# A change to a kernel

A Trainium2 kernel in raw Bass. Each change is traced through the code before it is run; then its result is given, and at the end why.

## The inputs

The reference program's inputs, by name, type and shape:

~~~text
L0_attn_x: float32 [8, 512, 128]
L0_attn_time_maa_x: float32 [1, 1, 128]
L0_attn_time_maa: float32 [4, 1, 1, 128]
L0_attn_time_maa_w1: float32 [128, 128]
L0_attn_time_maa_w2: float32 [4, 128, 32]
L0_attn_time_decay: float32 [1, 1, 128]
L0_attn_time_decay_w1: float32 [64, 128]
L0_attn_time_decay_w2: float32 [128, 64]
L0_attn_time_aaaaa: float32 [1, 1, 128]
L0_attn_time_aaa_w1: float32 [16, 128]
L0_attn_time_aaa_w2: float32 [128, 16]
L0_attn_time_kkk_w1: float32 [16, 128]
L0_attn_time_kkk_w2: float32 [128, 16]
L0_attn_gate_w1: float32 [128, 128]
L0_attn_gate_w2: float32 [128, 128]
L0_attn_time_misc_a: float32 [1, 1, 128]
L0_attn_ma_w1: float32 [16, 128]
L0_attn_ma_w2: float32 [128, 16]
L0_attn_time_misc_k: float32 [1, 1, 128]
L0_attn_mk_w1: float32 [16, 128]
L0_attn_mk_w2: float32 [128, 16]
L0_attn_receptance: float32 [128, 128]
L0_attn_key_w: float32 [128, 128]
L0_attn_value: float32 [128, 128]
L0_attn_output: float32 [128, 128]
L0_attn_ln_w: float32 [128]
L0_attn_ln_b: float32 [128]
L0_attn_time_faaaa: float32 [128]
L0_ffn_Wr: float32 [48, 128]
L0_ffn_W1: float32 [48, 4, 128, 128]
L0_ffn_b1: float32 [48, 4, 128]
L0_ffn_W2: float32 [48, 4, 128, 32]
L0_ffn_b2: float32 [48, 4, 32]
L1_attn_Wq: float32 [256, 128]
L1_attn_Wk: float32 [256, 128]
L1_attn_Wv: float32 [128, 128]
L1_attn_Wo: float32 [128, 128]
L1_ffn_Wg: float32 [128, 8]
L1_ffn_W1: float32 [8, 128, 512]
L1_ffn_b1: float32 [8, 512]
L1_ffn_W2: float32 [8, 512, 128]
L1_ffn_b2: float32 [8, 128]
L2_attn_qkv_w: float32 [128, 384]
L2_attn_qkv_b: float32 [384]
L2_attn_out_w: float32 [128, 128]
L2_attn_out_b: float32 [128]
L2_attn_g_attn: float32 [128]
L2_attn_b_attn: float32 [128]
L2_attn_g1: float32 [128]
L2_attn_b1: float32 [128]
L2_attn_g2: float32 [128]
L2_attn_b2: float32 [128]
L2_attn_w_ctx: float32 [128, 128]
L2_attn_w_x: float32 [128, 128]
L2_attn_b_inl: float32 [128]
L2_attn_ff_w1: float32 [128, 512]
L2_attn_ff_b1: float32 [512]
L2_attn_ff_w2: float32 [512, 128]
L2_attn_ff_b2: float32 [128]
L2_ffn_w1_w: float32 [512, 128]
L2_ffn_w1_s: float32 [512]
L2_ffn_w2_w: float32 [512, 128]
L2_ffn_w2_s: float32 [512]
L2_ffn_h1_w: float32 [512, 512]
L2_ffn_h1_s: float32 [512]
L2_ffn_h2_w: float32 [512, 512]
L2_ffn_h2_s: float32 [512]
L2_ffn_w3_w: float32 [128, 512]
L2_ffn_w3_s: float32 [128]
L3_attn_W_in: float32 [128, 812]
L3_attn_W_out: float32 [256, 128]
L3_attn_dt_bias: float32 [4]
L3_attn_B_bias: float32 [4, 128]
L3_attn_C_bias: float32 [4, 128]
L3_attn_B_norm_w: float32 [128]
L3_attn_C_norm_w: float32 [128]
L3_attn_D: float32 [4]
L3_ffn_Wq: float32 [128, 128]
L3_ffn_Wk: float32 [128, 128]
L3_ffn_Wv: float32 [128, 128]
L3_ffn_Wo: float32 [128, 128]
L3_ffn_Wff: float32 [128, 128]
~~~

## The kernel

This version passes the check below. Parts that the changes do not touch are left out, as marked.

~~~python
from contextlib import ExitStack
import numpy as np
import concourse.bass as bass
from concourse import mybir
F32 = mybir.dt.float32
BF16 = mybir.dt.bfloat16
U32 = mybir.dt.uint32
I32 = mybir.dt.int32
ALU = mybir.AluOpType
ACT = mybir.ActivationFunctionType
AX = mybir.AxisListType
B, T, C = 8, 512, 128
# ... lines 13 to 16 left out
LANES = 2
def sems(nc, ctx, tag, names, lanes=1):
    made = {n: [nc.alloc_semaphore(f"{tag}_{n}{a}") for a in range(lanes)] for n in names.split()}
    ctx.callback(clear, nc, [s for lane in made.values() for s in lane])
    return made if lanes > 1 else {n: s[0] for n, s in made.items()}
# ... lines 22 to 24 left out
def norm_phase(nc, K, layer, src="X", dst="XN", gain=None, shift=None):
    X, XN, cst = K[src], K[dst], K["cst"]
    L = 4
    with ExitStack() as ctx:
        S = sems(nc, ctx, f"n{layer}", "mean cent sq var std rstd gained xn", L)
        ps = ctx.enter_context(nc.psum_tensor(f"n{layer}_ps", [128, 2 * L, T], F32))
# ... lines 31 to 57 left out
                    if gain is None:
                        v.tensor_tensor(XN[:, bass.ds((n + a) * T, T)], xc[:, a, :], sq[:, a, :],
                                        ALU.mult).then_inc(S["xn"][a], 1)
                        continue
                    v.scalar_tensor_tensor(out=xc[:, a, :], in0=xc[:, a, :], scalar=gain, in1=sq[:, a, :],
                                           op0=ALU.mult, op1=ALU.mult).then_inc(S["gained"][a], 1)
                    v.wait_ge(S["gained"][a], i + 1)
                    v.tensor_scalar(XN[:, bass.ds((n + a) * T, T)], xc[:, a, :], shift, None,
                                    ALU.add).then_inc(S["xn"][a], 1)
        @block.scalar
        def _(act):
            with act.Fori(0, B // L) as i:
                n = i * L
                for a in range(L):
                    act.wait_ge(S["cent"][a], i + 1)
                    act.wait_ge(S["xn"][a], i)
                    act.activation(sq[:, a, :], xc[:, a, :], ACT.Square).then_inc(S["sq"][a], 1)
                for a in range(L):
                    act.wait_ge(S["var"][a], i + 1)
                    act.activation(sq[:, a, :], ps[:, L + a, :], ACT.Ln,
                                   bias=cst("eps")).then_inc(S["std"][a], 1)
                for a in range(L):
                    act.wait_ge(S["std"][a], i + 1)
                    act.activation(sq[:, a, :], sq[:, a, :], ACT.Exp, scale=-0.5).then_inc(S["rstd"][a], 1)
M = T // 2
PAIRQ = 16
KK, PP, BB, KV, RR, VV, BON, GG, YV = 0, 2, 3, 5, 7, 9, 11, 13, 15
# ... lines 85 to 114 stand in the diff
                    v.wait_ge(S["xf"][a], i)
                    v.tensor_tensor(xp[:, a, M:T], x[:, 0], x[:, 1], ALU.subtract)
                    v.tensor_tensor(xp[:, a, 1:M], x[:, 1, 0:M - 1], x[:, 0, 1:M], ALU.subtract)
                    v.tensor_scalar(xp[:, a, 0:1], XN[:, bass.ds((i * LANES + a) * T, 1)], -1.0, None,
                                    ALU.mult).then_inc(S["diff"][a], 1)
                    v.wait_ge(S["diff"][a], i + 1)
# ... lines 121 to 237 stand in the diff
                    last.then_inc(S["delta"][a], 1)
                for a in range(LANES):
                    pe.wait_ge(S["xf"][a], i + 1)
                    pe.matmul(ps[:, a, 0, :], W("receptance"), xf[:, a, 0, :], start=True, stop=True)
                    pe.matmul(ps[:, a, 1, :], W("gate_w1"), xf[:, a, 0, :], start=True, stop=True)
                    pe.matmul(ps[0:64, a, 2, :], W("kkk_mk_w1"), xf[:, a, 2, :], start=True, stop=True)
                    pe.matmul(ps[:, a, 3, :], W("decay_aaa_ma_w1"), xf[:, a, 1, :],
# ... lines 245 to 263 stand in the diff
                    pe.wait_ge(S["a"][a], i + 1)
# ... lines 265 to 326 stand in the diff
    cst, Xt, Acc, IDX, WGT = K["cst"], K["Xt"], K["Acc"], K["IDX"], K["WGT"]
    w1d, w2d, b1d, b2d = K["A"]["e_w1"], K["A"]["e_w2"], K["A"]["e_b1"], K["A"]["e_b2"]
    Qd, Yd = K["Qd"], K["Yd"]
    H, N = 16, 8
    Qh = Qd.rearrange("q b (h n) t -> q (b h) n t", n=N)
    CP = 32
    IT = M // CP // LANES
    USED = VV + 2
    EL = E // IT
    EG = 3
    with ExitStack() as ctx:
        S = sems(nc, ctx, "rs", "loaded steps stored", LANES)
        zeroed = sems(nc, ctx, "rs", "zeroed")["zeroed"]
        chain = sems(nc, ctx, "rsc", "chain")["chain"]
        land = ctx.enter_context(nc.sbuf_tensor("rs_land", [128, LANES, USED, N, CP], F32))
        st = ctx.enter_context(nc.sbuf_tensor("rs_st", [128, 2, N, N], F32))
        sa = ctx.enter_context(nc.sbuf_tensor("rs_sa", [128, 2, N], F32))
        parts = ctx.enter_context(nc.sbuf_tensor("rs_parts", [128, 7, N, N], F32))
        yp = ctx.enter_context(nc.sbuf_tensor("rs_yp", [128, 2, N, N], F32))
        y = ctx.enter_context(nc.sbuf_tensor("rs_y", [128, LANES, N, 2, CP], F32))
        X = sems(nc, ctx, "ex", "w xg idx fetched tps xgt hps h yps y added", EL)
        biases = sems(nc, ctx, "exb", "biases")["biases"]
        tps = ctx.enter_context(nc.psum_tensor("ex_tps", [128, 2, T], F32))
        hps = ctx.enter_context(nc.psum_tensor("ex_hps", [128, EG, S4, CAP], F32))
        yps = ctx.enter_context(nc.psum_tensor("ex_yps", [128, 2, 512], F32))
        w1 = ctx.enter_context(nc.sbuf_tensor("ex_w1", [128, EL, S4, 128], F32))
        w2 = ctx.enter_context(nc.sbuf_tensor("ex_w2", [128, EL, S4, 32], F32))
        b1 = ctx.enter_context(nc.sbuf_tensor("ex_b1", [128, E * S4], F32))
# ... lines 355 to 365 left out
        def _(sp):
            sp.dma_start(b1[:], b1d).then_inc(biases, 16)
            with sp.Fori(0, IT) as i:
                for a in range(LANES):
# ... lines 370 to 372 left out
                    for group in groups(a):
                        for e in group:
                            sp.wait_ge(X["yps"][e], i)
                            sp.dma_start(w1[:, e], w1d[i * EL + e].rearrange("s d m -> d s m")).then_inc(X["w"][e], 16)
# ... lines 377 to 411 left out
        def _(pe):
            with pe.Fori(0, IT) as i:
                for group in groups(0) + groups(1):
                    for e in group:
# ... lines 416 to 427 left out
                        for s in range(S4):
                            last = pe.matmul(hps[:, e % EG, s, :], w1[:, e, s, :], xgt[:, e, :], start=True, stop=True)
# ... lines 430 to 444 left out
        def _(v):
            def wide(q, m, a):
# ... lines 447 to 453 left out
            with v.Fori(0, IT) as i:
                for a in range(LANES):
                    v.wait_ge(S["loaded"][a], 16 * USED * (i + 1))
                    v.wait_ge(S["stored"][a], 16 * i)
                    def outputs(m, before):
                        if before:
                            v.wait_ge(chain, before)
                        return v.tensor_tensor(yp[:], both(st[:, m % 2]), wide(RR, m, a), ALU.mult)
                    def sums(m):
                        return v.tensor_reduce(y[:, a, :, :, m].rearrange("p v e -> p e v"), yp[:], AX.X, ALU.add)
                    ORDER = "kkm decay sa vk outer ym sum ysum".split()
# ... lines 465 to 467 left out
                    for m in range(CP):
# ... lines 469 to 471 left out
                        v.tensor_tensor(parts[:, 0:2], both(now), wide(KK, m, a), ALU.mult).then_inc(chain, 1)
                        v.tensor_tensor(parts[:, 2], now, land[:, a, PP, :, m].unsqueeze(1).to_broadcast([128, N, N]),
# ... lines 474 to 476 left out
                        v.tensor_tensor(parts[:, 5:7], tall(land[:, a, VV:VV + 2, :, m]), wide(KV, m, a),
                                        ALU.mult).then_inc(chain, 1)
                        v.wait_ge(chain, done(m, "sa"))
                        v.tensor_tensor(parts[:, 3:5], tall(sa[:]), wide(BB, m, a), ALU.mult).then_inc(chain, 1)
# ... lines 481 to 494 left out
        def _(act):
            act.wait_ge(biases, 16)
            with act.Fori(0, IT) as i:
                for n, group in enumerate(groups(0) + groups(1)):
                    for e in group:
                        act.wait_ge(X["tps"][e], i + 1)
                        act.wait_ge(X["hps"][e], i)
                        act.activation(xgt[:, e, :], tps[:, e % 2, 0:CAP], ACT.Copy).then_inc(X["xgt"][e], 1)
                    for e in group:
# ... lines 504 to 508 left out
                        for s in range(S4):
                            last = act.activation(h[:, e % EG, s, :], hps[:, e % EG, s, :], ACT.Gelu,
                                                  bias=b1[:, bass.ds((i * EL + e) * S4 + s, 1)])
                        last.then_inc(X["h"][e], 1)
                    for e in group:
                        act.wait_ge(X["yps"][e], i + 1)
                        act.wait_ge(X["added"][e], 16 * i)
                        act.activation(ye[:, e, :], yps[:, e % 2, 0:C], ACT.Copy,
                                       scale=WGT[:, bass.ds(i * EL + e, 1)]).then_inc(X["y"][e], 1)
                    if n % 2:
                        a = n // 2
                        act.wait_ge(S["steps"][a], i + 1)
                        act.dma_start(Yd[:, :, :, bass.ds((i * LANES + a) * CP, CP)], y[:, a]).then_inc(S["stored"][a], 16)
            for a in range(LANES):
                act.wait_ge(S["stored"][a], 16 * IT)
def rwkv_out_phase(nc, K):
    SX, cst, W, Qd, Yd = K["SX"], K["cst"], K["w0"], K["Qd"], K["Yd"]
    Yv = Yd.rearrange("(b h) v e m -> b (h v) e m", b=B)
    L = 4
    IT = B // L
    with ExitStack() as ctx:
        S = sems(nc, ctx, "ro", "loaded whole mean cent sq var std rstd yn ynb yb o sps s", L)
        ps = ctx.enter_context(nc.psum_tensor("ro_ps", [128, L, 2, T], F32))
        y = ctx.enter_context(nc.sbuf_tensor("ro_y", [128, L, 3, T], F32))
        yv = ctx.enter_context(nc.sbuf_tensor("ro_yv", [128, L, M], F32))
# ... lines 534 to 536 left out
        def _(sp):
            with sp.Fori(0, IT) as i:
                for a in range(L):
                    sp.wait_ge(S["sps"][a], i)
                    sp.dma_start(y[:, a, 0, 1:M], Yv[i * L + a, :, 0, 0:M - 1]).then_inc(S["loaded"][a], 16)
                    sp.dma_start(y[:, a, 0, M:T], Yv[i * L + a, :, 1]).then_inc(S["loaded"][a], 16)
                    sp.dma_start(y[:, a, 1:3, :].rearrange("p q (e m) -> p (q e) m", e=2),
                                 Qd[BON:BON + 4, i * L + a].rearrange("q c t -> c q t")).then_inc(S["loaded"][a], 16)
                    sp.dma_start(yv[:, a, :], Qd[YV, i * L + a]).then_inc(S["loaded"][a], 16)
        @block.tensor
        def _(pe):
            with pe.Fori(0, IT) as i:
                for a in range(L):
                    pe.wait_ge(S["whole"][a], i + 1)
# ... lines 551 to 563 left out
        def _(act):
            with act.Fori(0, IT) as i:
                for a in range(L):
                    act.wait_ge(S["cent"][a], i + 1)
                    act.wait_ge(S["yn"][a], i)
                    act.activation(sq[:, a, :], y[:, a, 0, :], ACT.Square).then_inc(S["sq"][a], 1)
                for a in range(L):
                    act.wait_ge(S["var"][a], i + 1)
                    act.activation(sq[:, a, :], ps[:, a, 1, :], ACT.Ln, bias=cst("gn_eps")).then_inc(S["std"][a], 1)
                for a in range(L):
                    act.wait_ge(S["std"][a], i + 1)
                    act.activation(sq[:, a, :], sq[:, a, :], ACT.Exp, scale=-0.5).then_inc(S["rstd"][a], 1)
                for a in range(L):
                    act.wait_ge(S["sps"][a], i + 1)
                    act.activation(SX[:, bass.ds((i * L + a) * T, T)].rearrange("p (m e) -> p e m", e=2),
                                   ps[:, a, 0, :].rearrange("p (e m) -> p e m", e=2), ACT.Copy).then_inc(S["s"][a], 1)
        @block.vector
        def _(v):
            with v.Fori(0, IT) as i:
                for a in range(L):
                    v.wait_ge(S["loaded"][a], 64 * (i + 1))
                    v.tensor_copy(y[:, a, 0, 0:1], yv[:, a, 0:1])
                    v.tensor_tensor(y[:, a, 0, 1:M], y[:, a, 0, 1:M], yv[:, a, 1:M], ALU.add).then_inc(S["whole"][a], 1)
                for a in range(L):
                    v.wait_ge(S["mean"][a], i + 1)
                    v.wait_ge(S["whole"][a], i + 1)
# ... lines 590 to 599 left out
def route_phase(nc, K):
    XN, cst, W, Xt, Acc, LOG = K["XN"], K["cst"], K["w0"], K["Xt"], K["Acc"], K["LOG"]
    IT = B // 2
    Xv = Xt.rearrange("(b j p) c -> b p j c", p=128, j=NB)
    with ExitStack() as ctx:
        S = sems(nc, ctx, "rt", "xs logps logit tps tok stored", 2)
        P = sems(nc, ctx, "rtp", "zero zeroed blank")
# ... lines 607 to 626 left out
        def _(act):
            act.wait_ge(P["blank"], 1)
            with act.Fori(0, IT) as i:
                for a in range(2):
                    act.wait_ge(S["tps"][a], i)
                    act.activation(xs[:, a, :], XN[:, bass.ds((a * IT + i) * T, T)],
                                   ACT.Copy).then_inc(S["xs"][a], 1)
                for a in range(2):
                    act.wait_ge(S["logps"][a], i + 1)
                    act.activation(LOG[half(a), bass.ds(i * T, T)], lps[half(a), a, :],
                                   ACT.Copy).then_inc(S["logit"][a], 1)
        @block.vector
        def _(v):
            v.memset(LOG[32:64], 0.0).then_inc(P["blank"], 1)
            v.memset(zero[:], 0.0).then_inc(P["zero"], 1)
            with v.Fori(0, IT) as i:
                for a in range(2):
                    v.wait_ge(S["tps"][a], i + 1)
                    v.wait_ge(S["stored"][a], 16 * i)
                    v.tensor_copy(tok[:, a], tps[:, a]).then_inc(S["tok"][a], 1)
        @block.sync
        def _(sp):
            sp.wait_ge(P["zero"], 1)
            sp.dma_start(Acc.rearrange("(p r) c -> p (r c)", p=128), zero[:]).then_inc(P["zeroed"], 16)
            with sp.Fori(0, IT) as i:
                for a in range(2):
                    sp.wait_ge(S["tok"][a], i + 1)
                    sp.dma_start(Xv[a * IT + i], tok[:, a]).then_inc(S["stored"][a], 16)
            sp.wait_ge(P["zeroed"], 16)
            for a in range(2):
                sp.wait_ge(S["stored"][a], 16 * IT)
def best_eight(v, K, P, r):
    LOG, best, at, top, where = K["LOG"], K["BEST"], K["AT"], K["TOP"], K["WHERE"]
    eight = bass.ds(r * 8, 8)
    v.wait_ge(P["taken"], r)
    v.wait_ge(P["kept"], r)
    v.nop(nofuse=True)
    v.max(top[:], LOG[:]).then_inc(P["best"], 1)
    v.wait_ge(P["best"], r + 1)
    v.nop(nofuse=True)
    v.max_index(where[:], top[:], LOG[:]).then_inc(P["at"], 1)
    v.wait_ge(P["at"], r + 1)
    v.nop(nofuse=True)
    v.match_replace(LOG[:], top[:], LOG[:], -3.0e38).then_inc(P["taken"], 1)
    v.tensor_copy(best[:, eight], top[:])
    v.tensor_copy(at[:, eight], where[:]).then_inc(P["kept"], 1)
def choice_phase(nc, K):
    cst, IDX, WGT, best, at = K["cst"], K["IDX"], K["WGT"], K["BEST"], K["AT"]
    H = K["LOG"].shape[0]
    half = lambda a: slice(64 * a, 64 * a + E)
    with ExitStack() as ctx:
        P = sems(nc, ctx, "ch", "atf turned side flipped at2 val first diff gated rows neg e rsum w cols idx")
# ... lines 679 to 685 left out
        first = ctx.enter_context(nc.sbuf_tensor("ch_first", [128, E], F32))
        second = ctx.enter_context(nc.sbuf_tensor("ch_second", [128, E], F32))
        diff = ctx.enter_context(nc.sbuf_tensor("ch_diff", [128, E], F32))
# ... lines 689 to 705 left out
        def _(act):
            act.wait_ge(P["neg"], 1)
            act.activation(w[:], rps[:], ACT.Exp, bias=small[:, 0:1], accum_out=small[:, 1:2]).then_inc(P["e"], 1)
        @block.vector
        def _(v):
# ... lines 711 to 714 left out
            v.tensor_tensor(first[:], t[:, 0, half(0)], fps[:, 0, :], ALU.is_ge).then_inc(P["first"], 1)
# ... lines 716 to 718 left out
            v.tensor_tensor(diff[:], t[:, 1, half(0)], second[:], ALU.subtract).then_inc(P["diff"], 1)
            v.wait_ge(P["first"], 1)
# ... lines 721 to 732 left out
def collect_phase(nc, K):
    GX, cst, Acc = K["GX"], K["cst"], K["Acc"]
    Av = Acc.rearrange("(b j p) c -> b p j c", p=128, j=NB)
    with ExitStack() as ctx:
        S = sems(nc, ctx, "co", "loaded tps g", LANES)
# ... lines 738 to 763 left out
def choose_phase(nc, K):
    XN, cst, W, Sd, Gd = K["XN"], K["cst"], K["w1"], K["Sd"], K["Gd"]
    IT = B // LANES
    PER = 128 // E1
    with ExitStack() as ctx:
        S = sems(nc, ctx, "ch", "logps score", LANES)
        P = sems(nc, ctx, "chp", "out back thr0 cand count total keep thr gt need eqn off rank ok sel gate stored")
# ... lines 771 to 773 left out
        sc = ctx.enter_context(nc.sbuf_tensor("ch_sc", [128, NT // PER], F32))
# ... lines 775 to 848 left out
def ffn1_phase(nc, K):
    XN, GX, W, Gd = K["XN"], K["GX"], K["w1"], K["Gd"]
    F = 4
    with ExitStack() as ctx:
        S = sems(nc, ctx, "f1", "gates used x")
        H = sems(nc, ctx, "f1h", "ps act yps t", E1)
        w1 = ctx.enter_context(nc.sbuf_tensor("f1_w1s", [128, E1, F * 128], F32))
        w2 = ctx.enter_context(nc.sbuf_tensor("f1_w2s", [128, E1, F, C], F32))
# ... lines 857 to 861 left out
        HB = [sems(nc, ctx, f"f1b{f}", "ps act", E1) for f in range(F)]
# ... lines 863 to 899 left out
        def _(act):
            with act.Fori(0, B) as i:
                for e in range(E1):
# ... lines 903 to 906 left out
                    for f in range(F):
                        act.wait_ge(HB[f]["ps"][e], i + 1)
                        act.activation(h[:, e % 2, f, :], hps[:, f, :], ACT.Gelu,
                                       bias=W("ffb1")[:, e * F + f:e * F + f + 1]).then_inc(HB[f]["act"][e], 1)
# ... lines 911 to 926 left out
def inertia_phase(nc, K):
    XN, SX, cst, W = K["XN"], K["SX"], K["cst"], K["w2"]
    ITERS, F = 8, 4
    L = 4
    IT = B // L
    with ExitStack() as ctx:
        S = sems(nc, ctx, "in", "x2 v0 mean cent sq var std rstd gained n "
                 "x3 mean2 cent2 sq2 var2 std2 rstd2 gained2 n2 out", L)
        small = sems(nc, ctx, "inw", "w")["w"]
        R = sems(nc, ctx, "inr", "pre u t v xs", L)
        HF = sems(nc, ctx, "inf", "ps h used", L)
        ps = ctx.enter_context(nc.psum_tensor("in_ps", [128, L, 2, T], F32))
        sb = lambda name, *n: ctx.enter_context(nc.sbuf_tensor("in_" + name, [128, L, *n, T], F32))
# ... lines 940 to 989 left out
        def _(act):
            with act.Fori(0, IT) as i:
# ... lines 992 to 1014 left out
                for f in range(F):
                    for a in range(L):
# ... lines 1017 to 1021 left out
                        act.activation(h[:, a, f % 2, :], ps[:, a, 0, :], ACT.Gelu,
                                       bias=W("ff_b1")[:, f:f + 1]).then_inc(HF["h"][a], 1)
# ... lines 1024 to 1072 left out
def split_phase(nc, K, tag, src, wq, wk, wv, tiles, dim, bias=None, qscale=1.0):
# ... lines 1074 to 1077 left out
    with ExitStack() as ctx:
        S = sems(nc, ctx, tag, "xs vps v ones")
        U = [sems(nc, ctx, f"{tag}{a}", "ps f hi r1 mid lo stored", N) for a in range(1)][0]
        ps = ctx.enter_context(nc.psum_tensor(tag + "_ps", [128, N, T], F32))
        vps = ctx.enter_context(nc.psum_tensor(tag + "_vps", [128, NB, C], F32))
# ... lines 1083 to 1100 left out
        def _(act):
            with act.Fori(0, B) as i:
                for n in range(N):
                    act.wait_ge(U["ps"][n], i + 1)
                    act.wait_ge(U["r1"][n], i)
                    act.activation(f[:, n, :], ps[:, n, :], ACT.Identity, scale=qscale if n < tiles else 1.0,
                                   bias=0.0 if bias is None else bias[:, n:n + 1]).then_inc(U["f"][n], 1)
# ... lines 1108 to 1149 left out
GROUPS, GH = 4, 4
def open_bank(pe, K, bank):
    pe.matmul(bank, K["zero"][:, 0:128], K["zero"][:], start=True, stop=False, skip_group_check=True)
def causal_phase(nc, K, tag, dst, D, softmax):
    VA, Pd, cst, out = K["VA"], K["Pd"], K["cst"], K[dst]
# ... lines 1155 to 1160 left out
    with ExitStack() as ctx:
        S = sems(nc, ctx, tag, "ready count half vc sums vsum den rec num y")
        G = sems(nc, ctx, tag + "g", "blank loaded out va av placed", GROUPS)
        HD = sems(nc, ctx, tag + "h", "score power kept3 kept1", H)
        ps = ctx.enter_context(nc.psum_tensor(tag + "_ps", [128, 2, 3 * T], F32))
        O = ctx.enter_context(nc.psum_tensor(tag + "_o", [128, 2, T], F32))
        qs = ctx.enter_context(nc.sbuf_tensor(tag + "_qs", [128, GROUPS, GH, T], BF16))
# ... lines 1168 to 1257 left out
        def _(act):
            with act.Fori(0, B) as i:
                for h in range(H):
# ... lines 1261 to 1266 left out
                    act.activation(pw[:, h % BUF, 0:SPAN], ps[:, h % 2, 0:SPAN],
                                   ACT.Exp if softmax else ACT.Square, scale=SC[0],
                                   bias=0.0 if softmax else cst("rhalf")).then_inc(HD["power"][h], 1)
# ... lines 1270 to 1365 left out
def maxima_and_mlp_phase(nc, K):
    XN, GX, W = K["XN"], K["GX"], K["w2f"]
    F = 4
    STEPS = F + 4 * F + 2
    Pd, Md, cst = K["Pd"], K["Md"], K["cst"]
    H, D = GROUPS * GH, 8
    R = len(TERMS) * D
    LOADS = 16 * 2 * len(TERMS)
    with ExitStack() as ctx:
        S = sems(nc, ctx, "mx", "tps hi mid stored")
        G = sems(nc, ctx, "mxg", "loaded", GROUPS)["loaded"]
        U = sems(nc, ctx, "mxu", "far top", 3)
        M = sems(nc, ctx, "gm", "ops out")
        L = [sems(nc, ctx, f"gm{n}", "ps sb", F) for n in range(4)]
        ps = ctx.enter_context(nc.psum_tensor("mx_ps", [128, 3, T], F32))
# ... lines 1381 to 1386 left out
        qs = ctx.enter_context(nc.sbuf_tensor("mx_qs", [R, GROUPS, GH, T], BF16))
        ks = ctx.enter_context(nc.sbuf_tensor("mx_ks", [R, GROUPS, GH, T], BF16))
        mx = ctx.enter_context(nc.sbuf_tensor("mx_mx", [128, NB, H], F32))
# ... lines 1390 to 1481 left out
        def _(act):
            with act.Fori(0, B) as i:
                for f in range(F):
                    act.wait_ge(L[0]["ps"][f], i + 1)
                    act.wait_ge(L[3]["ps"][F - 1], i)
                    act.activation(h1[:, f, :], mps[:, 2 * f % F, :], ACT.Silu,
                                   scale=W("s1")[:, f:f + 1]).then_inc(L[0]["sb"][f], 1)
                for n, dst, sc in ((2, h1, "sh1"), (3, h2, "sh2")):
                    for f in range(F):
# ... lines 1491 to 1493 left out
                        act.activation(dst[:, f, :], mps[:, f, :], ACT.Gelu,
                                       scale=W(sc)[:, f:f + 1]).then_inc(L[n]["sb"][f], 1)
# ... lines 1496 to 1498 left out
def project_phase(nc, K, tag, name, w, bias=0.0):
    X = K[name]
    L = 4
    with ExitStack() as ctx:
        S = sems(nc, ctx, tag, "ps out", L)
        ps = ctx.enter_context(nc.psum_tensor(tag + "_ps", [128, L, T], F32))
# ... lines 1505 to 1513 left out
        def _(act):
            with act.Fori(0, B // L) as i:
                for a in range(L):
                    act.wait_ge(S["ps"][a], i + 1)
                    act.activation(X[:, bass.ds((i * L + a) * T, T)], ps[:, a, :], ACT.Identity,
                                   bias=bias).then_inc(S["out"][a], 1)
def column_attention_phase(nc, K):
    GX, VA, Pd, cst = K["GX"], K["VA"], K["Pd"], K["cst"]
    H, D = GROUPS * GH, 8
    R, M = 128, 32
# ... lines 1524 to 1526 left out
    with ExitStack() as ctx:
        G = sems(nc, ctx, "cag", "loaded out placed", GROUPS)
        U = sems(nc, ctx, "cau", "score top exp", NB)
        V = sems(nc, ctx, "cav", "value", BUF * NB)
        HD = sems(nc, ctx, "cah", "rz vz", H)
        S = sems(nc, ctx, "ca", "blank vs0")
        ps = ctx.enter_context(nc.psum_tensor("ca_ps", [128, NB, T], F32))
        O = ctx.enter_context(nc.psum_tensor("ca_o", [128, 2, T], F32))
        qs = ctx.enter_context(nc.sbuf_tensor("ca_qs", [R, 2, GH, T], BF16))
        ks = ctx.enter_context(nc.sbuf_tensor("ca_ks", [R, 2, GH, T], BF16))
        pw = ctx.enter_context(nc.sbuf_tensor("ca_pw", [128, BUF, NB, T], F32))
        mx = ctx.enter_context(nc.sbuf_tensor("ca_mx", [128, H, NB], F32))
# ... lines 1539 to 1605 left out
        def _(act):
            with act.Fori(0, B) as i:
                for h in range(H):
                    for jk in range(NB):
                        act.wait_ge(V["value"][h % BUF * NB + jk], i * (H // BUF) + h // BUF)
                        act.wait_ge(U["top"][jk], i * H + h + 1)
                        act.activation(pw[:, h % BUF, jk, :], ps[:, jk, :], ACT.Exp,
                                       bias=mx[:, h, jk:jk + 1], accum_out=z[:, h, jk:jk + 1]).then_inc(U["exp"][jk], 1)
# ... lines 1614 to 1647 left out
def l2_gelu_phase(nc, K):
    GX, cst, W = K["GX"], K["cst"], K["w3"]
    L = 4
    IT = B // L
    with ExitStack() as ctx:
        S = sems(nc, ctx, "lg", "z z1 sq ss std rs n w w1 sq2 ss2 std2 rs2 n2 out", L)
        ps = ctx.enter_context(nc.psum_tensor("lg_ps", [128, L, 2, T], F32))
# ... lines 1655 to 1678 left out
        def _(act):
            with act.Fori(0, IT) as i:
                for tag, src in (("", "z1"), ("2", "w1")):
# ... lines 1682 to 1684 left out
                    for a in range(L):
                        act.wait_ge(S["ss" + tag][a], i + 1)
                        act.activation(sq[:, a, :], ps[:, a, 1, :], ACT.Ln,
                                       bias=cst("tiny")).then_inc(S["std" + tag][a], 1)
# ... lines 1689 to 1706 left out
def ssm_rows_phase(nc, K):
    XN, cst, W, Rd, COL = K["XN"], K["cst"], K["w3a"], K["Rd"], K["COL"]
    HB = B * 4
    with ExitStack() as ctx:
        S = sems(nc, ctx, "sr", "ps z az ez lz sp a1 adt ell sub gam bd beta cps col stored sp2")
        ps = ctx.enter_context(nc.psum_tensor("sr_ps", [HB, 3, T], F32))
# ... lines 1713 to 1772 left out
def ssm_phase(nc, K):
    XN, SX, cst, W, Rd, COL = K["XN"], K["SX"], K["cst"], K["w3a"], K["Rd"], K["COL"]
# ... lines 1775 to 1778 left out
    with ExitStack() as ctx:
        S = sems(nc, ctx, "ss", "xs dx rows bcps ang angsb pj2 xt sq ms std rs norm at th n n1 c1 c2 clamp "
                 "sin abs cos cosm yz sps s z0 z0sb z1 z1sb")
        HD = sems(nc, ctx, "sh", "cps b0 t2 turned qk dd dec m1 m2 dm a y", H)
        ps = ctx.enter_context(nc.psum_tensor("ss_ps", [128, 8, T], F32))
        sb = lambda name, *n: ctx.enter_context(nc.sbuf_tensor("ss_" + name, [128, *n], F32))
# ... lines 1785 to 1789 left out
        mm, own = sb("mm", H, NB, 128), sb("own", NB, 128)
# ... lines 1791 to 2095 left out
    wide = lambda w: w.T.reshape(4, 128, -1).transpose(1, 0, 2).reshape(128, -1)
# ... lines 2097 to 2109 left out
    z, x, bb, cc, dt, aa, trap, ang = [w[:, o[n]:o[n + 1]] for n in range(8)]
# ... lines 2111 to 2183 left out
def update_phase(nc, K, layer, out=None):
    X, SX, GX = K["X"], K["SX"], K["GX"]
# ... lines 2186 to 2188 left out
        S = sems(nc, ctx, f"u{layer}", "gate prod added stored", 1)
# ... lines 2190 to 2227 left out
        K = {"A": A}
# ... lines 2229 to 2241 left out
        first = [weights(ctx, "cst"), (K["X"][:], A["x"])]
# ... lines 2243 to 2314 left out
    I = {n: _np.asarray(a) for n, a in inputs.items()}
# ... lines 2316 to 2334 left out
~~~

## The check

Each version is built for the chip and then run in the instruction-level simulator with its race detector on. The run must end, and the outputs must be finite and agree with the reference within bounds. A version can fail by a data race, a semaphore race, a deadlock, NaN or inf, wrong values, a read of memory that it has not written, or a refusal by the build. The simulator fills memory that was never written with NaN and refuses most reads of bytes that still belong to an earlier tile. The race detector takes semaphore waits and drains, with what follows from them, as order. Queue order serves between TensorE's matmuls and transposes, except in the row-tile case below; on another engine it does not order a compute instruction's write after an earlier compute instruction's read, whatever the distance. It also counts as data races, when nothing orders them, two engines on one PSUM bank and 32-partition quadrant, reads included; two matmuls from different row tiles of one tiling mode into one bank and quadrant; and two Pool instructions in which different Q7 cores both read or both write the same 16 partitions, the cores being counted from each operand's start partition. A wait on an engine's compute instruction covers its earlier compute instructions. Most reads of SBUF or PSUM bytes last written under another tensor's name are refused, padding included.

## Change 1, to the kernel above

~~~diff
--- before.py
+++ after.py
@@ -85,30 +85,45 @@
 def rwkv_pre_phase(nc, K):
     XN, cst, W, Qd = K["XN"], K["cst"], K["w0"], K["Qd"]
     with ExitStack() as ctx:
-        S = sems(nc, ctx, "rp", "dots mm wide pairw corr pairs bb diff xxx mixps mix delta xf lowps lowr low hips hev kksq z "
+        S = sems(nc, ctx, "rp", "dots mm wide pairw corr pairs bb kv diff xxx mixps mix delta xf lowps low hips hev kksq z "
                  "lateps a ma mk nrm az ez lz w ew wm km f1 f2 k2 kn rn kkn b vps v k3 rk bonps q stored", LANES)
         ps = ctx.enter_context(nc.psum_tensor("rp_ps", [128, LANES, 4, T], F32))
         sb = lambda name, n: ctx.enter_context(nc.sbuf_tensor("rp_" + name, [128, LANES, n, T], F32))
         xp = ctx.enter_context(nc.sbuf_tensor("rp_xp", [128, LANES, T], F32))
         xf = sb("xf", 4)
-        t = sb("t", 6)
-        ew = sb("ew", 1)
-        q = ctx.enter_context(nc.sbuf_tensor("rp_q", [128, LANES, PAIRQ, M], F32))
+        z = sb("z", 1)
+        ts = [sb(f"t{n}", 5) for n in range(2)]
+        ews = [sb(f"ew{n}", 1) for n in range(2)]
+        tile = ctx.enter_context(nc.sbuf_tensor("rp_q", [128, LANES, PAIRQ, M], F32))
+        lent = [K[n][:].rearrange("p (s m) -> p s m", m=M) for n in ("SX", "GX")]
+        qs = [[tile[:, 0], tile[:, 1]], lent]
         P = sems(nc, ctx, "rpp", "best at taken kept")
         block = ctx.enter_context(nc.Block())
         IT = B // LANES
         ROUNDS = CAP // 8 // IT
         def halves(i, a):
             return XN[:, bass.ds((i * LANES + a) * T, T)].rearrange("p (m e) -> p e m", e=2)
-        def whole(a, first):
-            return q[:, a, first:first + 2, :].rearrange("p e m -> p (e m)")
+        def buffers(i):
+            return ts[i % 2], ews[i % 2], qs[i % 2]
+        def whole(tile, first):
+            return tile[:, first:first + 2, :].rearrange("p e m -> p (e m)")
         def split(tile):
             return tile.rearrange("p (e m) -> p e m", e=2)
         def twice(half):
             return half.unsqueeze(1).to_broadcast([128, 2, M])
         @block.vector
         def _(v):
-            with v.Fori(0, IT) as i:
+            def correct(i):
+                t, ew, q = buffers(i)
+                for a in range(LANES):
+                    v.wait_ge(S["dots"][a], i + 1)
+                    v.wait_ge(S["bb"][a], i + 1)
+                    v.wait_ge(S["v"][a], i + 1)
+                    v.tensor_tensor(split(t[:, a, 2, :]), split(ps[:, a, 2, :]), twice(q[a][:, KK]), ALU.mult)
+                    v.tensor_tensor(t[:, a, 3, 0:M], ps[:, a, 3, 0:M], q[a][:, BB + 1], ALU.mult)
+                    v.tensor_tensor(q[a][:, YV], ps[:, a, 3, M:T], q[a][:, VV], ALU.mult).then_inc(S["corr"][a], 1)
+            for i in range(IT):
+                t, ew, q = buffers(i)
                 for a in range(LANES):
                     x = halves(i, a)
                     v.wait_ge(S["rk"][a], i)
@@ -121,117 +136,124 @@
                     v.wait_ge(S["mixps"][a], i)
                     v.wait_ge(S["ew"][a], i)
                     v.wait_ge(S["wm"][a], i)
-                    v.scalar_tensor_tensor(out=split(t[:, a, 0, :]), in0=split(xp[:, a, :]), scalar=W("maa_x"), in1=x,
+                    v.scalar_tensor_tensor(out=split(z[:, a, 0, :]), in0=split(xp[:, a, :]), scalar=W("maa_x"), in1=x,
                                            op0=ALU.mult, op1=ALU.add).then_inc(S["xxx"][a], 1)
                 best_eight(v, K, P, i * ROUNDS)
+                if i:
+                    correct(i - 1)
                 for a in range(LANES):
                     x = halves(i, a)
                     v.wait_ge(S["delta"][a], i + 1)
-                    v.wait_ge(S["pairs"][a], i)
+                    if i:
+                        v.wait_ge(S["pairs"][a], i - 1)
                     for f in range(4):
-                        last = v.scalar_tensor_tensor(out=t[:, a, 1 + f, :], in0=ps[:, a, f, :],
+                        last = v.scalar_tensor_tensor(out=t[:, a, f, :], in0=ps[:, a, f, :],
                                                       scalar=W("maa")[:, f:f + 1], in1=xp[:, a, :],
                                                       op0=ALU.add, op1=ALU.mult)
                     last.then_inc(S["f1"][a], 1)
                     v.wait_ge(S["f1"][a], 2 * i + 1)
                     for f in range(4):
-                        last = v.tensor_tensor(split(xf[:, a, f, :]), split(t[:, a, 1 + f, :]), x, ALU.add)
+                        last = v.tensor_tensor(split(xf[:, a, f, :]), split(t[:, a, f, :]), x, ALU.add)
                     last.then_inc(S["xf"][a], 1)
-                for a in range(LANES):
-                    v.wait_ge(S["lowps"][a], i + 1)
-                    v.wait_ge(S["stored"][a], 16 * i)
-                    v.tensor_copy(whole(a, RR), ps[:, a, 0, :]).then_inc(S["lowr"][a], 1)
                 best_eight(v, K, P, i * ROUNDS + 1)
                 for a in range(LANES):
                     v.wait_ge(S["hips"][a], i + 1)
-                    v.tensor_copy(whole(a, GG), ps[:, a, 0, :])
-                    v.tensor_copy(whole(a, KV), ps[:, a, 1, :])
-                    v.tensor_scalar(t[:, a, 0, :], ps[:, a, 3, :], W("decay"), None,
+                    if i:
+                        v.wait_ge(S["stored"][a], 16 * (i - 1))
+                    v.tensor_scalar(z[:, a, 0, :], ps[:, a, 3, :], W("decay"), None,
                                     ALU.add).then_inc(S["z"][a], 1)
-                    v.tensor_copy(whole(a, KK), ps[:, a, 2, :]).then_inc(S["hev"][a], 1)
+                    v.tensor_copy(whole(q[a], KK), ps[:, a, 2, :]).then_inc(S["hev"][a], 1)
                 best_eight(v, K, P, i * ROUNDS + 2)
+                best_eight(v, K, P, i * ROUNDS + 3)
                 for a in range(LANES):
                     v.wait_ge(S["lz"][a], i + 1)
-                    v.scalar_tensor_tensor(out=t[:, a, 0, :], in0=t[:, a, 0, :], scalar=0.0, in1=t[:, a, 1, :],
+                    v.scalar_tensor_tensor(out=z[:, a, 0, :], in0=z[:, a, 0, :], scalar=0.0, in1=t[:, a, 0, :],
                                            op0=ALU.min, op1=ALU.subtract).then_inc(S["w"][a], 1)
                     v.wait_ge(S["mk"][a], i + 1)
                     v.wait_ge(S["w"][a], i + 1)
-                    v.scalar_tensor_tensor(out=t[:, a, 2, :], in0=t[:, a, 0, :], scalar=-0.5, in1=t[:, a, 5, :],
+                    v.scalar_tensor_tensor(out=t[:, a, 1, :], in0=z[:, a, 0, :], scalar=-0.5, in1=t[:, a, 4, :],
                                            op0=ALU.add, op1=ALU.mult).then_inc(S["wm"][a], 1)
-                    v.scalar_tensor_tensor(out=t[:, a, 1, :], in0=t[:, a, 4, :], scalar=-1.0, in1=t[:, a, 3, :],
+                    v.scalar_tensor_tensor(out=t[:, a, 0, :], in0=t[:, a, 3, :], scalar=-1.0, in1=t[:, a, 2, :],
                                            op0=ALU.add, op1=ALU.mult).then_inc(S["f1"][a], 1)
                     v.wait_ge(S["f1"][a], 2 * i + 2)
-                    v.tensor_tensor(t[:, a, 1, :], t[:, a, 4, :], t[:, a, 1, :],
+                    v.tensor_tensor(t[:, a, 0, :], t[:, a, 3, :], t[:, a, 0, :],
                                     ALU.subtract).then_inc(S["f2"][a], 1)
                     v.wait_ge(S["f2"][a], i + 1)
-                    v.tensor_tensor(whole(a, KV), whole(a, KV), t[:, a, 1, :],
+                    v.wait_ge(S["kv"][a], i + 1)
+                    v.tensor_tensor(whole(q[a], KV), whole(q[a], KV), t[:, a, 0, :],
                                     ALU.mult).then_inc(S["k2"][a], 1)
                     v.wait_ge(S["km"][a], i + 1)
                     v.wait_ge(S["k2"][a], i + 1)
-                    v.tensor_tensor(whole(a, KV), whole(a, KV), t[:, a, 2, :],
+                    v.tensor_tensor(whole(q[a], KV), whole(q[a], KV), t[:, a, 1, :],
                                     ALU.mult).then_inc(S["k3"][a], 1)
                     v.wait_ge(S["rn"][a], i + 1)
-                    v.tensor_tensor(whole(a, KK), whole(a, KK), xf[:, a, 1, :],
+                    v.tensor_tensor(whole(q[a], KK), whole(q[a], KK), xf[:, a, 1, :],
                                     ALU.mult).then_inc(S["kkn"][a], 1)
                     v.wait_ge(S["kkn"][a], i + 1)
-                    v.scalar_tensor_tensor(out=whole(a, BB), in0=whole(a, KK), scalar=-1.0, in1=t[:, a, 3, :],
+                    v.scalar_tensor_tensor(out=whole(q[a], BB), in0=whole(q[a], KK), scalar=-1.0, in1=t[:, a, 2, :],
                                            op0=ALU.mult, op1=ALU.mult).then_inc(S["bb"][a], 1)
                     v.wait_ge(S["k3"][a], i + 1)
-                    v.scalar_tensor_tensor(out=t[:, a, 1, :], in0=whole(a, RR), scalar=W("faaaa"),
-                                           in1=whole(a, KV), op0=ALU.mult, op1=ALU.mult).then_inc(S["rk"][a], 1)
-                    v.wait_ge(S["vps"][a], i + 1)
-                    v.tensor_copy(whole(a, VV), ps[:, a, 0, :]).then_inc(S["v"][a], 1)
+                    v.scalar_tensor_tensor(out=t[:, a, 0, :], in0=whole(q[a], RR), scalar=W("faaaa"),
+                                           in1=whole(q[a], KV), op0=ALU.mult, op1=ALU.mult).then_inc(S["rk"][a], 1)
                     v.wait_ge(S["v"][a], i + 1)
                     v.wait_ge(S["bonps"][a], i + 1)
-                    v.tensor_tensor(whole(a, BON), ps[:, a, 1, :], whole(a, VV),
+                    v.tensor_tensor(whole(q[a], BON), ps[:, a, 1, :], whole(q[a], VV),
                                     ALU.mult).then_inc(S["q"][a], 1)
-                best_eight(v, K, P, i * ROUNDS + 3)
-                for a in range(LANES):
-                    v.wait_ge(S["dots"][a], i + 1)
-                    v.wait_ge(S["bb"][a], i + 1)
-                    v.tensor_tensor(split(t[:, a, 3, :]), split(ps[:, a, 2, :]), twice(q[:, a, KK]), ALU.mult)
-                    v.tensor_tensor(t[:, a, 4, 0:M], ps[:, a, 3, 0:M], q[:, a, BB + 1], ALU.mult)
-                    v.tensor_tensor(q[:, a, YV], ps[:, a, 3, M:T], q[:, a, VV], ALU.mult).then_inc(S["corr"][a], 1)
+            correct(IT - 1)
         @block.gpsimd
         def _(g):
-            with g.Fori(0, IT) as i:
-                for a in range(LANES):
-                    carried = q[:, a, KK + 1:RR + 1:RR - KK - 1, :]
+            for i in range(IT):
+                t, ew, q = buffers(i)
+                for a in range(LANES):
+                    carried = q[a][:, KK + 1:RR + 1:RR - KK - 1, :]
                     w0, w1 = ew[:, a, 0, 0:M], ew[:, a, 0, M:T]
                     g.wait_ge(S["kkn"][a], i + 1)
-                    g.wait_ge(S["lowr"][a], i + 1)
+                    g.wait_ge(S["low"][a], i + 1)
                     g.wait_ge(S["bb"][a], i + 1)
                     g.wait_ge(S["f2"][a], i + 1)
                     g.wait_ge(S["wm"][a], i + 1)
-                    g.wait_ge(S["corr"][a], i)
-                    g.tensor_tensor(split(t[:, a, 4, :]), twice(q[:, a, BB]), carried, ALU.mult)
+                    g.tensor_tensor(split(t[:, a, 3, :]), twice(q[a][:, BB]), carried, ALU.mult)
                     g.wait_ge(S["k3"][a], i + 1)
-                    g.tensor_tensor(split(t[:, a, 5, :]), twice(q[:, a, KV]), carried, ALU.mult).then_inc(S["mm"][a], 1)
+                    g.tensor_tensor(split(t[:, a, 4, :]), twice(q[a][:, KV]), carried, ALU.mult).then_inc(S["mm"][a], 1)
                     g.wait_ge(S["ew"][a], i + 1)
-                    g.tensor_tensor(split(t[:, a, 2, :]), twice(w0), carried, ALU.mult).then_inc(S["wide"][a], 1)
-                    g.tensor_tensor(q[:, a, PP], w0, w1, ALU.mult)
+                    g.tensor_tensor(split(t[:, a, 1, :]), twice(w0), carried, ALU.mult).then_inc(S["wide"][a], 1)
+                    g.tensor_tensor(q[a][:, PP], w0, w1, ALU.mult)
                     g.wait_ge(S["mm"][a], i + 1)
                     g.wait_ge(S["rk"][a], i + 1)
-                    g.tensor_tensor(q[:, a, BB], q[:, a, BB], w1, ALU.mult)
-                    g.tensor_tensor(q[:, a, KV], q[:, a, KV], w1, ALU.mult).then_inc(S["pairw"][a], 1)
+                    g.tensor_tensor(q[a][:, BB], q[a][:, BB], w1, ALU.mult)
+                    g.tensor_tensor(q[a][:, KV], q[a][:, KV], w1, ALU.mult).then_inc(S["pairw"][a], 1)
+                for a in range(LANES):
                     g.wait_ge(S["corr"][a], i + 1)
                     g.wait_ge(S["wide"][a], i + 1)
                     g.wait_ge(S["pairw"][a], i + 1)
                     g.wait_ge(S["rk"][a], i + 1)
-                    g.tensor_tensor(q[:, a, KK + 1], t[:, a, 2, 0:M], t[:, a, 3, 0:M], ALU.add)
-                    g.tensor_tensor(q[:, a, RR, 0:M - 1], t[:, a, 2, M + 1:T], t[:, a, 3, M + 1:T], ALU.add)
-                    g.tensor_tensor(q[:, a, KV], q[:, a, KV], t[:, a, 4, 0:M], ALU.add).then_inc(S["pairs"][a], 1)
+                    g.tensor_tensor(q[a][:, KK + 1], t[:, a, 1, 0:M], t[:, a, 2, 0:M], ALU.add)
+                    g.tensor_tensor(q[a][:, RR, 0:M - 1], t[:, a, 1, M + 1:T], t[:, a, 2, M + 1:T], ALU.add)
+                    g.tensor_tensor(q[a][:, KV], q[a][:, KV], t[:, a, 3, 0:M], ALU.add).then_inc(S["pairs"][a], 1)
         @block.tensor
         def _(pe):
-            with pe.Fori(0, IT) as i:
+            def dots(i):
+                t, ew, q = buffers(i)
+                for a in range(LANES):
+                    pe.wait_ge(S["mm"][a], i + 1)
+                    pe.wait_ge(S["nrm"][a], i + 1)
+                    pe.wait_ge(S["mk"][a], i + 1)
+                    for n in range(2):
+                        last = pe.matmul(ps[:, a, 2 + n, :], cst("headsum"), t[:, a, 3 + n, :], start=True, stop=True)
+                    last.then_inc(S["dots"][a], 1)
+            for i in range(IT):
+                t, ew, q = buffers(i)
                 for a in range(LANES):
                     pe.wait_ge(S["xxx"][a], i + 1)
                     pe.wait_ge(S["q"][a], i)
+                    pe.wait_ge(S["v"][a], i)
+                    pe.matmul(ps[:, a, 0, :], W("maa_w1"), z[:, a, 0, :],
+                              start=True, stop=True).then_inc(S["mixps"][a], 1)
+                if i:
+                    dots(i - 1)
+                for a in range(LANES):
+                    pe.wait_ge(S["mix"][a], i + 1)
                     pe.wait_ge(S["corr"][a], i)
-                    pe.matmul(ps[:, a, 0, :], W("maa_w1"), t[:, a, 0, :],
-                              start=True, stop=True).then_inc(S["mixps"][a], 1)
-                for a in range(LANES):
-                    pe.wait_ge(S["mix"][a], i + 1)
                     for f in range(4):
                         r = slice(32 * f, 32 * f + 32)
                         last = pe.matmul(ps[:, a, f, :], W("maa_w2")[r, :], xf[r, a, 0, :], start=True, stop=True)
@@ -245,19 +267,19 @@
                               start=True, stop=True).then_inc(S["lowps"][a], 1)
                 for a in range(LANES):
                     pe.wait_ge(S["low"][a], i + 1)
-                    pe.wait_ge(S["lowr"][a], i + 1)
-                    pe.matmul(ps[:, a, 0, :], W("gate_w2"), t[:, a, 1, :], start=True, stop=True)
+                    pe.matmul(ps[:, a, 0, :], W("gate_w2"), t[:, a, 0, :], start=True, stop=True)
                     pe.matmul(ps[:, a, 1, :], W("key_w"), xf[:, a, 2, :], start=True, stop=True)
                     pe.matmul(ps[:, a, 2, :], W("key_w"), xf[:, a, 2, :], start=True, stop=False)
-                    pe.matmul(ps[:, a, 2, :], W("kkk_w2"), t[0:32, a, 2, :], start=False, stop=True)
-                    pe.matmul(ps[:, a, 3, :], W("decay_w2"), t[0:64, a, 3, :],
+                    pe.matmul(ps[:, a, 2, :], W("kkk_w2"), t[0:32, a, 1, :], start=False, stop=True)
+                    pe.matmul(ps[:, a, 3, :], W("decay_w2"), t[0:64, a, 2, :],
                               start=True, stop=True).then_inc(S["hips"][a], 1)
                 for a in range(LANES):
                     pe.wait_ge(S["hev"][a], i + 1)
+                    pe.wait_ge(S["kv"][a], i + 1)
                     pe.wait_ge(S["kksq"][a], i + 1)
-                    pe.matmul(ps[:, a, 0, :], W("aaa_w2")[64:96, :], t[64:96, a, 3, :], start=True, stop=True)
-                    pe.matmul(ps[:, a, 1, :], W("ma_w2")[96:128, :], t[96:128, a, 3, :], start=True, stop=True)
-                    pe.matmul(ps[:, a, 3, :], W("mk_w2")[32:64, :], t[32:64, a, 2, :], start=True, stop=True)
+                    pe.matmul(ps[:, a, 0, :], W("aaa_w2")[64:96, :], t[64:96, a, 2, :], start=True, stop=True)
+                    pe.matmul(ps[:, a, 1, :], W("ma_w2")[96:128, :], t[96:128, a, 2, :], start=True, stop=True)
+                    pe.matmul(ps[:, a, 3, :], W("mk_w2")[32:64, :], t[32:64, a, 1, :], start=True, stop=True)
                     pe.matmul(ps[:, a, 2, :], cst("headsum"), xf[:, a, 0, :],
                               start=True, stop=True).then_inc(S["lateps"][a], 1)
                 for a in range(LANES):
@@ -265,62 +287,67 @@
                     pe.matmul(ps[:, a, 0, :], W("value"), xf[:, a, 3, :],
                               start=True, stop=True).then_inc(S["vps"][a], 1)
                     pe.wait_ge(S["rk"][a], i + 1)
-                    pe.matmul(ps[:, a, 1, :], cst("headsum"), t[:, a, 1, :],
+                    pe.matmul(ps[:, a, 1, :], cst("headsum"), t[:, a, 0, :],
                               start=True, stop=True).then_inc(S["bonps"][a], 1)
-                for a in range(LANES):
-                    pe.wait_ge(S["mm"][a], i + 1)
-                    pe.wait_ge(S["nrm"][a], i + 1)
-                    pe.wait_ge(S["mk"][a], i + 1)
-                    for n in range(2):
-                        last = pe.matmul(ps[:, a, 2 + n, :], cst("headsum"), t[:, a, 4 + n, :], start=True, stop=True)
-                    last.then_inc(S["dots"][a], 1)
+            dots(IT - 1)
         @block.scalar
         def _(act):
-            with act.Fori(0, IT) as i:
+            for i in range(IT):
+                t, ew, q = buffers(i)
                 for a in range(LANES):
                     act.wait_ge(S["mixps"][a], i + 1)
                     act.wait_ge(S["vps"][a], i)
                     act.activation(xf[:, a, 0, :], ps[:, a, 0, :], ACT.Tanh).then_inc(S["mix"][a], 1)
                 for a in range(LANES):
                     act.wait_ge(S["lowps"][a], i + 1)
-                    act.activation(t[:, a, 1, :], ps[:, a, 1, :], ACT.Tanh)
-                    act.activation(t[0:32, a, 2, :], ps[0:32, a, 2, :], ACT.Tanh)
-                    act.activation(t[32:64, a, 2, :], ps[32:64, a, 2, :], ACT.Copy)
-                    act.activation(t[0:64, a, 3, :], ps[0:64, a, 3, :], ACT.Tanh)
-                    act.activation(t[64:128, a, 3, :], ps[64:128, a, 3, :], ACT.Copy).then_inc(S["low"][a], 1)
-                for a in range(LANES):
-                    act.wait_ge(S["hev"][a], i + 1)
-                    act.activation(xf[:, a, 0, :], whole(a, KK), ACT.Square).then_inc(S["kksq"][a], 1)
+                    if i:
+                        act.wait_ge(S["stored"][a], 16 * (i - 1))
+                    act.activation(whole(q[a], RR), ps[:, a, 0, :], ACT.Copy)
+                    act.activation(t[:, a, 0, :], ps[:, a, 1, :], ACT.Tanh)
+                    act.activation(t[0:32, a, 1, :], ps[0:32, a, 2, :], ACT.Tanh)
+                    act.activation(t[32:64, a, 1, :], ps[32:64, a, 2, :], ACT.Copy)
+                    act.activation(t[0:64, a, 2, :], ps[0:64, a, 3, :], ACT.Tanh)
+                    act.activation(t[64:128, a, 2, :], ps[64:128, a, 3, :], ACT.Copy).then_inc(S["low"][a], 1)
+                for a in range(LANES):
+                    act.wait_ge(S["hips"][a], i + 1)
+                    act.activation(whole(q[a], GG), ps[:, a, 0, :], ACT.Copy)
+                    act.activation(whole(q[a], KV), ps[:, a, 1, :], ACT.Copy).then_inc(S["kv"][a], 1)
+                    act.activation(xf[:, a, 0, :], ps[:, a, 2, :], ACT.Square).then_inc(S["kksq"][a], 1)
                 for a in range(LANES):
                     act.wait_ge(S["lateps"][a], i + 1)
-                    act.activation(t[:, a, 3, :], ps[:, a, 0, :], ACT.Sigmoid, bias=W("aaaaa")).then_inc(S["a"][a], 1)
-                    act.activation(t[:, a, 4, :], ps[:, a, 1, :], ACT.Sigmoid, bias=W("misc_a"))
-                    act.activation(t[:, a, 5, :], ps[:, a, 3, :], ACT.Sigmoid, bias=W("misc_k")).then_inc(S["mk"][a], 1)
+                    act.activation(t[:, a, 2, :], ps[:, a, 0, :], ACT.Sigmoid, bias=W("aaaaa")).then_inc(S["a"][a], 1)
+                    act.activation(t[:, a, 3, :], ps[:, a, 1, :], ACT.Sigmoid, bias=W("misc_a"))
+                    act.activation(t[:, a, 4, :], ps[:, a, 3, :], ACT.Sigmoid, bias=W("misc_k")).then_inc(S["mk"][a], 1)
                 for a in range(LANES):
                     act.activation(xf[:, a, 1, :], ps[:, a, 2, :], ACT.Ln, bias=cst("tiny")).then_inc(S["nrm"][a], 1)
                 for a in range(LANES):
                     act.wait_ge(S["z"][a], i + 1)
-                    act.activation(t[:, a, 1, :], t[:, a, 0, :], ACT.Abs).then_inc(S["az"][a], 1)
+                    act.activation(t[:, a, 0, :], z[:, a, 0, :], ACT.Abs).then_inc(S["az"][a], 1)
                     act.wait_ge(S["az"][a], i + 1)
-                    act.activation(t[:, a, 1, :], t[:, a, 1, :], ACT.Exp, scale=-1.0).then_inc(S["ez"][a], 1)
+                    act.activation(t[:, a, 0, :], t[:, a, 0, :], ACT.Exp, scale=-1.0).then_inc(S["ez"][a], 1)
                     act.wait_ge(S["nrm"][a], i + 1)
                     act.activation(xf[:, a, 1, :], xf[:, a, 1, :], ACT.Exp, scale=-0.5).then_inc(S["rn"][a], 1)
                     act.wait_ge(S["ez"][a], i + 1)
-                    act.activation(t[:, a, 1, :], t[:, a, 1, :], ACT.Ln, bias=1.0).then_inc(S["lz"][a], 1)
+                    act.activation(t[:, a, 0, :], t[:, a, 0, :], ACT.Ln, bias=1.0).then_inc(S["lz"][a], 1)
                 for a in range(LANES):
                     act.wait_ge(S["w"][a], i + 1)
-                    act.wait_ge(S["pairs"][a], i)
-                    act.activation(ew[:, a, 0, :], t[:, a, 0, :], ACT.Exp, bias=cst("mhalf")).then_inc(S["ew"][a], 1)
+                    if i:
+                        act.wait_ge(S["pairs"][a], i - 1)
+                    act.activation(ew[:, a, 0, :], z[:, a, 0, :], ACT.Exp, bias=cst("mhalf")).then_inc(S["ew"][a], 1)
                     act.wait_ge(S["wm"][a], i + 1)
-                    act.activation(t[:, a, 2, :], t[:, a, 2, :], ACT.Exp).then_inc(S["km"][a], 1)
+                    act.activation(t[:, a, 1, :], t[:, a, 1, :], ACT.Exp).then_inc(S["km"][a], 1)
+                for a in range(LANES):
+                    act.wait_ge(S["vps"][a], i + 1)
+                    act.activation(whole(q[a], VV), ps[:, a, 0, :], ACT.Copy).then_inc(S["v"][a], 1)
         @block.sync
         def _(sp):
-            with sp.Fori(0, IT) as i:
+            for i in range(IT):
+                t, ew, q = buffers(i)
                 for a in range(LANES):
                     sp.wait_ge(S["q"][a], i + 1)
                     sp.wait_ge(S["corr"][a], i + 1)
                     sp.wait_ge(S["pairs"][a], i + 1)
-                    sp.dma_start(Qd[:, i * LANES + a].rearrange("q c t -> c q t"), q[:, a]).then_inc(S["stored"][a], 16)
+                    sp.dma_start(Qd[:, i * LANES + a].rearrange("q c t -> c q t"), q[a]).then_inc(S["stored"][a], 16)
             for a in range(LANES):
                 sp.wait_ge(S["stored"][a], 16 * IT)
 def scan_and_experts_phase(nc, K):
~~~

### Trace

1. The diff, hunk by hunk.
 - Setup: semaphore `lowr` goes and `kv` comes. `t` (6 slots) becomes two `ts` of 5 plus `z`, and `ew` becomes two. `q` alternates between `rp_q` lanes and the lent `SX`/`GX`.
 - `Fori` becomes a Python `range` on every engine.
 - Vector: `xxx` goes to `z`. `correct(i - 1)` moves to after the first `best_eight` of the next trip. The RR, GG, KV and VV copies are gone.
 - Gpsimd: lane loop split, with the pair sums last. The `corr >= i` wait is gone.
 - Tensor: `dots(i - 1)` runs after mixps. Waits on `v` and `kv` are added, and `corr` moves to delta.
 - Scalar: gains the copies of RR, GG, KV and VV, and Square reads `ps[:, a, 2, :]`.
 - Sync: `q[a]` is stored, with `stored` waits now at `16 * (i - 1)`.

2. Shapes. B = 8 and LANES = 2 give IT = 4. Each of `SX` and `GX` is sliced elsewhere by `(i * L + a) * T`, so at least 8 * 512 = 4096 columns, or 16 slots of 256 = PAIRQ. Do the lent buffers get all 16 slots written before the DMA reads them? KK 0-1, PP 2, BB 3-4, KV 5-6, RR 7-8, VV 9-10, BON 11-12, GG 13-14, YV 15: each has a writer in the trip. The slice `KK + 1:RR + 1:RR - KK - 1` is 1:8:6, slots 1 and 7, as before. Closed. The phase order that decides whether SX and GX are free here is left out.

3. Space and semaphores. Growth is z 4 KiB, ts 40 against 24 KiB, ews 8 against 4 KiB: 24 KiB in all. The resident total cannot be formed, as the weight tensors are left out. The semaphore count is unchanged, one name out and one in.

4. z reuse. On trip 1 vector waits `mixps >= 1`, `ew >= 1` and `wm >= 1` before it writes z. The readers are the PE mixps matmul, scalar Abs and Exp (Abs sits before `ew` on that queue) and vector's own `w` and `wm`. All are covered.

5. t reuse. Trip 2 writes `ts[0]` again. Vector waits `pairs >= 1`, the gpsimd sums of trip 0, which themselves waited for `corr` of trip 0. `corr` waited for `dots`, so PE's reads of slots 3 and 4 are finished. `bonps` of trip 0 was awaited before `q`. `ews[0]` on trip 2 has the same `pairs >= 1` wait on scalar. Closed for both parities; trip 3 does the same with 2.

6. PSUM banks across the moved dots. mixps of trip 1 writes bank `ps[a, 0]`. Its last reader is now scalar's VV copy, covered by `v >= 1`. dots(0) writes banks 2 and 3 after `nrm >= 1` and `mk >= 1`, the last scalar readers. The delta matmuls wait for `corr >= 1`, vector's last read of banks 2 and 3, and bank 1 is covered by `q >= 1`. Closed.

7. lowps to hips. Scalar now reads banks 0 to 3 in one run and increments `low`; PE waits for `low` before overwriting them. The removed `lowr` wait is replaced by that, and gpsimd waits for `low` before using RR. Closed.

8. The hips stage. PE finishes banks 0 to 3 and increments `hips`. Vector runs:
 `v.wait_ge(S["hips"][a], i + 1)`, the z read of `ps[:, a, 3, :]`, then `v.tensor_copy(whole(q[a], KK), ps[:, a, 2, :]).then_inc(S["hev"][a], 1)`.
 Scalar runs: `act.wait_ge(S["hips"][a], i + 1)`, copies from banks 0 and 1, then `act.activation(xf[:, a, 0, :], ps[:, a, 2, :], ACT.Square)`.
 Do vector and scalar ever order their two accesses to bank 2? The old scalar line waited for `hev` and read SBUF `whole(a, KK)`. That wait is removed and the source is now PSUM. On trip 0, lane 0, `hips` = 1 releases both engines. Vector's earlier waits on this trip, `diff`, `delta`, `f1` and the `best_eight` semaphores among them, are none of them after `kksq`. Scalar's earlier waits are on `lowps`, `low`'s inputs and `mixps`, none after `hev`. The first joining points are PE's waits on `hev`, `kv` and `kksq`, which come after both reads.

9. Both reads span 128 partitions, so all four quadrants of one 2 KiB bank. The Trainium skill's PSUM page states that a ScalarE read with a VectorE read on one bank and quadrant collides, with wrong data possible, and that the hardware does not arbitrate. The check counts reads too. The suspicion is confirmed: an unordered pair on bank 2, both lanes, every trip. `best_eight` before vector's copy may delay it in time, but it carries no semaphore from scalar.

10. `stored` across two buffers. Trip 2 waits `stored >= 16`, meant for the DMA of trip 0. The sync loop issues trip 1's DMA after `q`, `corr` and `pairs` of trip 1, with no wait on trip 0's completion, and `correct(1)` precedes vector's trip 2 wait. So the increments of DMA 0 and DMA 1 can both be in flight on one semaphore while the wait stands. The DMA page warns that such a wait can pass on a mixture. This is a second fault, reached only from trip 2.

11. KV and VV. Vector waits `kv` before multiplying KV and `v` before BON; `correct` waits `v`. Gpsimd writes KV only after `mm` and `rk`. PE waits for `kv` before overwriting bank 1. Nothing further here.

12. Ranking. The bank 2 pair appears on trip 0 and no wait orders it under any schedule. The `stored` ambiguity comes two trips later. No cycle of waits shows: correct(0) needs dots(0), which follows mixps(1), and that needs `xxx` of trip 1, already issued. The forecast is a data race report for the PSUM bank shared by the scalar Square and the vector copy of KK, with the semaphore race as the alternative.

Verdict before the run: it fails with a data race (chance of passing: 6 in 100).

### Result

The version failed with a data race.

~~~text
PsumBankConflict: PSUM bank conflict (core 0): Activation READ(rp_ps) and the earlier DVE READ(rp_ps) both use PSUM bank 2, partitions 0-31, and nothing orders them: the earlier instruction is DVE instruction #63 and engine Activation is only synchronized with DVE instructions through #56.
Prior Instruction I-529 : DVE TensorCopy out=[dt.float32@rp_q_set:[[8192, 128], [1, 512]]] in=[dt.float32@rp_ps_set+1024:[[4096, 128], [1, 512]]]  update:S[rp_hev0]++1
Current Instruction I-1584 : ACT Activation out=[dt.float32@rp_xf_set:[[4096, 128], [1, 512]]] in=[dt.float32@rp_ps_set+1024:[[4096, 128], [1, 512]], 0, 1, 0] func=ActivationFunctionType.Square  update:S[rp_kksq0]++1
~~~

## Trying a fix

Step 8 found it: DVE's `hev` copy and Activation's `kksq` Square both read `rp_ps` bank 2 after `hips`; Square needs a `hev` wait. Step 10's `stored` fault needs ordered DMAs. Steps 11 and 12 missed a cycle: vector lane 0 awaits `v`, while scalar awaits lane 1's `w`.

~~~diff
--- before.py
+++ after.py
@@ -313,4 +313,5 @@
                     act.activation(whole(q[a], GG), ps[:, a, 0, :], ACT.Copy)
                     act.activation(whole(q[a], KV), ps[:, a, 1, :], ACT.Copy).then_inc(S["kv"][a], 1)
+                    act.wait_ge(S["hev"][a], i + 1)
                     act.activation(xf[:, a, 0, :], ps[:, a, 2, :], ACT.Square).then_inc(S["kksq"][a], 1)
                 for a in range(LANES):
@@ -337,5 +338,4 @@
                     act.wait_ge(S["wm"][a], i + 1)
                     act.activation(t[:, a, 1, :], t[:, a, 1, :], ACT.Exp).then_inc(S["km"][a], 1)
-                for a in range(LANES):
                     act.wait_ge(S["vps"][a], i + 1)
                     act.activation(whole(q[a], VV), ps[:, a, 0, :], ACT.Copy).then_inc(S["v"][a], 1)
@@ -348,4 +348,5 @@
                     sp.wait_ge(S["corr"][a], i + 1)
                     sp.wait_ge(S["pairs"][a], i + 1)
+                    sp.wait_ge(S["stored"][a], 16 * i)
                     sp.dma_start(Qd[:, i * LANES + a].rearrange("q c t -> c q t"), q[a]).then_inc(S["stored"][a], 16)
             for a in range(LANES):
~~~

The `hev` wait orders both bank 2 reads. The sync wait puts each lane's `stored` increments after the preceding DMA's, so waits one trip back count only finished transfers. With the VV copy inside the `km` loop, lane 0's `v` no longer needs lane 1's `w`; lane 1's `vps` needs only lane 0's `rk`, which precedes the vector's `v` wait. No space or semaphore is added. The unseen use of `SX` and `GX` remains the main risk. Chance of passing: 80 in 100.

The patched version passed the check.

The run confirms the patched version as a whole; no chip ran it, and no hunk was tested alone. The patch cures the collision. It gives up the overlap of Square with the KK copy, and of one lane's consecutive DMAs, where a semaphore per buffer would order less. In "needs only lane 0's `rk`", "only" is false: lane 1's `vps` also needs lane 1's `a`, made earlier. No other printed place needs mending.

## Why change 1 failed

The deciding rule stands in the check and in the Trainium skill's PSUM page: two engines on one bank and quadrant collide, reads included. The original kernel was protected twice, by `act.wait_ge(S["hev"][a], i + 1)` and because Square read `whole(a, KK)` in SBUF. A chip would be at risk too: the page measures wrong data and error 1004 for a ScalarE read beside a VectorE read. How far these two overlap in time was not run.

The trace in hindsight. The forecast was right, and by the right cause: step 8 decided it, with step 9.

Step 12 is false: "No cycle of waits shows". Vector waits for `v` of lane 0 before lane 1's `w`, and scalar's separate VV loop comes after its waits for both lanes' `w`. That is a deadlock on trip 0, after the reported pair (not run alone). Step 11's "Nothing further here" overlooks it. The original was free of it, since vector made `v` itself. In the patched version the VV copy stands in the same lane loop.

Step 10's fault holds by reading: the increments of the trip 1 DMA were ordered neither after the trip 2 wait nor after the increments which that wait counts. Sync's wait for `16 * i` gives the second order (failing form not run alone). The deadlock stops the failing form on trip 0, so this fault can be reached only once the cycle is mended; step 12's "comes two trips later" overlooks that.

Step 1 is false in "Sync: `q[a]` is stored, with `stored` waits now at `16 * (i - 1)`": those waits are vector's and scalar's, and sync waits for `16 * IT`.

Step 2's slicing of GX rests on left-out lines.

To carry over. When an activation's source is moved from an SBUF copy to the PSUM bank behind it, check that waits, direct or through other engines, order it with every other engine's access to that bank in the same 32-partition quadrants, reads included. When a producer moves to another engine, run both engines' lane loops against each other for a cycle.
